# Graph transformer layer with neighbour mean, Taylor attention and top-1 experts

A Trainium2 kernel in raw Bass, and a series of changes to it. Each change is traced through the code, then its result is given.

The 625 nodes are held as five tiles of 125 rows, and five engine programs run side by side, ordered only by semaphores. DVE and ACT build one-hot source rows and step-shaped destination rows in the two buffers of `oh`, and PE multiplies them into PSUM; differences of neighbouring columns give the count matrix `AT`. In between, PE and ACT form q, k, v and the left projection, and the attention weights 1 + u + u²/2 are summed through `Square` with the denominator built from `MA`, `ks` and `blk`. Pool scatters the rows by chosen expert to `rows_sorted`, SP loads them back, and PE runs an expert on a tile only where a flag bit is set. Counting semaphores such as `oh_free`, `qkv_copied` and `acc_ready` say when a buffer or bank may be reused.

## The inputs

The reference program's inputs, by name, type and shape:

~~~text
x: float32 [625, 256]
src: int32 [20000]
dst: int32 [20000]
L0_gnn_W_l: float32 [256, 256]
L0_gnn_W_r: float32 [256, 256]
L0_gnn_b_r: float32 [256]
L0_mix_Wqkv: float32 [768, 256]
L0_mix_bqkv: float32 [768]
L0_mix_Wproj: float32 [256, 256]
L0_mix_bproj: float32 [256]
L0_mix_temperature: float32 [1, 8, 1, 1]
L0_ffn_W1: float32 [256, 1024]
L0_ffn_b1: float32 [1024]
L0_ffn_Wg: float32 [1024, 8]
L0_ffn_bg: float32 [8]
L0_ffn_Wd: float32 [8, 1024, 256]
L0_ffn_bd: float32 [8, 256]
~~~

## The kernel

This version passes the check below.

~~~python
from contextlib import ExitStack
import concourse.bass as bass
from concourse import mybir
F32 = mybir.dt.float32
F16 = mybir.dt.float16
BF16 = mybir.dt.bfloat16
I32 = mybir.dt.int32
U32 = mybir.dt.uint32
ALU = mybir.AluOpType
ACT = mybir.ActivationFunctionType
AX = mybir.AxisListType
P = 128
LN_EPS = 1e-5
NORM_EPS = 1e-12
def gps_layer(nc, x, src, dst, w_qkv, b_qkv, w_lr, b_r, w_proj, b_proj, temp,
              w1, b1, wg, bg, wd, bd, rows_sorted, out):
    N, C = x.shape
    TP = 125
    T = N // TP
    KC = C // P
    NCH = src.shape[1]
    GC = 8
    NG = NCH // GC
    OHW = TP * (T - 1) + P
    H = temp.shape[1]
    D = C // H
    HG = P // D
    SC2 = float(D) ** 0.5
    SC = SC2 ** 0.5
    HID = w1.shape[2]
    KH = HID // P
    E = bg.shape[1]
    HALF = [(0, (N + 1) // 2), ((N + 1) // 2, N)]
    HW = HALF[0][1]
    BANK = 512
    SPLIT = [(0, BANK), (BANK, N)]
    assert N == T * TP and NG * GC == NCH and NG % 2 == 0 and H == 2 * HG
    with ExitStack() as ctx:
        def sb(name, shape, dt=F32):
            return ctx.enter_context(nc.sbuf_tensor(name, shape, dt))
        def sem(name):
            return ctx.enter_context(nc.semaphore(name))
        ps = ctx.enter_context(nc.psum_tensor("ps", [P, 8, BANK], F32))
        psf = ps[:, :, :].rearrange("p b n -> p (b n)")
        x_sb = sb("x_sb", [TP, T, C])
        src_i = sb("src_i", [TP, NCH], I32)
        dst_i = sb("dst_i", [TP, NCH], I32)
        wqkv_sb = sb("wqkv_sb", [P, KC, 3 * C])
        bqkv_sb = sb("bqkv_sb", [1, 3 * C])
        wlr_sb = sb("wlr_sb", [P, KC, 2 * C])
        wproj_sb = sb("wproj_sb", [P, KC, C])
        br_sb = sb("br_sb", [TP, C])
        bproj_sb = sb("bproj_sb", [TP, C])
        temp_sb = sb("temp_sb", [TP, H])
        w1_sb = sb("w1_sb", [P, KC, HID])
        b1_sb = sb("b1_sb", [P, KH])
        wg_sb = sb("wg_sb", [P, KH, E])
        bg_sb = sb("bg_sb", [TP, E])
        wd_sb = sb("wd_sb", [P, E, KH, C])
        bd_sb = sb("bd_sb", [E, C])
        ident = sb("ident", [P, P])
        blk = sb("blk", [P, P])
        identh = sb("identh", [P, P], F16)
        node_ids = sb("node_ids", [TP, OHW], F16)
        ids_m1 = sb("ids_m1", [TP, OHW], F16)
        ones_c = sb("ones_c", [P, P])
        sc2_col = sb("sc2_col", [P, 1])
        zeros = sb("zeros", [TP, BANK], BF16)
        thr = sb("thr", [TP, T + 1])
        bits = sb("bits", [1, T])
        erank = sb("erank", [TP, E])
        src_f = sb("src_f", [TP, NCH])
        dst_f = sb("dst_f", [TP, NCH])
        half_dst = sb("half_dst", [TP, NCH])
        in_tile = sb("in_tile", [TP, T, NG])
        flag_f = sb("flag_f", [1, T, NG])
        flag_g = sb("flag_g", [1, NG])
        flags = sb("flags", [1, NG], I32)
        big = sb("big", [P, 2 * 2 * GC * OHW // 2])
        at_sb = sb("at_sb", [P, T * N])
        qk_sb = sb("qk_sb", [P, 2560])
        oh = big[0:TP, :].bitcast(BF16).rearrange("p (b w j n) -> p b w j n", b=2, w=2, j=GC)
        ge = big[0:TP, 0:(T + 1) * NCH].rearrange("p (k n) -> p k n", k=T + 1)
        inr = big[0:TP, (T + 1) * NCH:(2 * T + 1) * NCH].rearrange("p (k n) -> p k n", k=T)
        hT = big[:, 0:KH * N].rearrange("p (k n) -> p k n", k=KH)
        st = big[:, 0:H * N].bitcast(F16).rearrange("p (w h n) -> p w h n", w=2, h=H)
        qT = big[:, H * N:(H + 2) * N].rearrange("p (k n) -> p k n", k=2)
        rn = big[:, (H + 2) * N:(H + 4) * N].rearrange("p (k n) -> p k n", k=2)
        RW = rows_sorted.shape[1]
        row = sb("row", [TP, T, RW])
        x2 = row[:, :, 0:C]
        x2n = row[:, :, C:2 * C]
        selp = row[:, :, 2 * C:2 * C + E]
        node = row[:, :, 2 * C + E]
        bn = sb("bn", [TP, T, 6])
        mv = sb("mv", [TP, T, 2])
        rstd = sb("rstd", [TP, T])
        xn = x2n
        xnT = sb("xnT", [P, KC, N])
        xb = sb("xb", [TP, T, C])
        qk = qk_sb[0:TP, :].rearrange("p (t c) -> p t c", t=T)
        sq = at_sb[0:TP, 0:T * 2 * C].rearrange("p (t c) -> p t c", t=T)
        hl = row[:, :, 0:2 * C].bitcast(F16).rearrange("p t (w h i d) -> p t w h i d", w=2, h=H, i=2)
        v = sb("v", [TP, T, C])
        z = sb("z", [TP, T, C + 1])
        nrm = sb("nrm", [TP, 2, T, H])
        MA = sb("MA", [P, 2, P])
        ks = sb("ks", [P, 2])
        vs = sb("vs", [P, 2])
        NGB = 4
        g = qk_sb[0:TP, 0:NGB * 2 * HW].rearrange("p (b i n) -> p b i n", b=NGB, i=2)
        yT = sb("yT", [P, 2, N])
        uq = yT
        AT = at_sb[0:TP, :].rearrange("p (s n) -> p s n", s=T)
        cnt = sb("cnt", [TP, T])
        x2nT = xnT
        lg = sb("lg", [TP, T, E])
        mx = sb("mx", [TP, T])
        ex = sb("ex", [TP, T, E])
        se = sb("se", [TP, T])
        eq = sb("eq", [TP, T, E])
        rk = sb("rk", [TP, T])
        tri = sb("tri", [TP, TP])
        tot = sb("tot", [TP, E, T])
        inc = sb("inc", [TP, E, T])
        at_e = sb("at_e", [TP, E, T])
        pos_f = sb("pos_f", [TP, T])
        pos = sb("pos", [TP, T], U32)
        node_u = sb("node_u", [TP, T], U32)
        eflag_f = sb("eflag_f", [1, T, E])
        eflag_g = sb("eflag_g", [1, E])
        eflags = sb("eflags", [1, E], I32)
        selT = sb("selT", [E, N])
        in_e = sem("in_e")
        in_x = sem("in_x")
        in_wqkv = sem("in_wqkv")
        in_bqkv = sem("in_bqkv")
        in_wlr = sem("in_wlr")
        in_bias = sem("in_bias")
        in_wproj = sem("in_wproj")
        in_w1 = sem("in_w1")
        in_gate = sem("in_gate")
        in_wd = sem("in_wd")
        in_bd = sem("in_bd")
        pool_const = sem("pool_const")
        pool_chain = sem("pool_chain")
        dve_chain = sem("dve_chain")
        flag_rows = sem("flag_rows")
        flag_sum = sem("flag_sum")
        flags_ready = sem("flags_ready")
        oh_ready = sem("oh_ready")
        steps_ready = sem("steps_ready")
        half_ready = sem("half_ready")
        st_ps = sem("st_ps")
        A_left = sem("A_left")
        st_copied_a = sem("st_copied_a")
        st_copied_v = sem("st_copied_v")
        hl_ready = sem("hl_ready")
        oh_free = sem("oh_free")
        var_ready = sem("var_ready")
        std_ready = sem("std_ready")
        xn_ready = sem("xn_ready")
        xT_ps = sem("xT_ps")
        xT_ready = sem("xT_ready")
        qkv_ps = sem("qkv_ps")
        qkv_copied = sem("qkv_copied")
        norm_sq = sem("norm_sq")
        norm_sd = sem("norm_sd")
        scales_ready = sem("scales_ready")
        qkT_ps = sem("qkT_ps")
        qkT_copied = sem("qkT_copied")
        A_done = sem("A_done")
        A_copied = sem("A_copied")
        xb_ready = sem("xb_ready")
        m_ps = sem("m_ps")
        m_ready = sem("m_ready")
        u_ps = sem("u_ps")
        u_ready = sem("u_ready")
        n_ps = sem("n_ps")
        n_ready = sem("n_ready")
        s_ps = sem("s_ps")
        g_ready = sem("g_ready")
        g_used = sem("g_used")
        y_ready = sem("y_ready")
        rp_ps = sem("rp_ps")
        x2_ready = sem("x2_ready")
        f_ps = sem("f_ps")
        h_ready = sem("h_ready")
        lg_ps = sem("lg_ps")
        ex_in = sem("ex_in")
        ex_ready = sem("ex_ready")
        rank_in = sem("rank_in")
        rank_ps = sem("rank_ps")
        pos_ready = sem("pos_ready")
        rows_sent = sem("rows_sent")
        rows_back = sem("rows_back")
        esum_ps = sem("esum_ps")
        eflags_ready = sem("eflags_ready")
        selT_ps = sem("selT_ps")
        selT_ready = sem("selT_ready")
        bd_ps = sem("bd_ps")
        acc_ready = sem("acc_ready")
        e_ps = sem("e_ps")
        out_sent = sem("out_sent")
        AW = TP + 1
        def a_block(s, t):
            return ps[:, s, AW * t:AW * (t + 1)] if t < 4 else ps[:, 5 + s // 4, AW * (s % 4):AW * (s % 4 + 1)]
        def count_parts():
            for s in range(T):
                yield tiles(AT[:, s, 0:4 * TP]), ps[0:TP, s, 0:4 * AW].rearrange("p (t n) -> p t n", n=AW)
            yield AT[:, 0:4, 4 * TP:N], ps[0:TP, 5, 0:4 * AW].rearrange("p (t n) -> p t n", n=AW)
            yield AT[:, 4, 4 * TP:N], ps[0:TP, 6, 0:AW]
        ACT_STEPS = (4, 5)
        def wide(b):
            return psf[:, BANK * b:BANK * b + T * P].rearrange("p (t n) -> p t n", n=P)[:, :, 0:TP]
        def wide_h(b):
            return ps[:, b, :].bitcast(F16)[:, 0:T * P].rearrange("p (t n) -> p t n", n=P)[:, :, 0:TP]
        ST_BANKS = (6, 7, 4, 5)
        def tiles(row):
            return row.rearrange("p (t n) -> p t n", n=TP)
        units = [(hg, hf, m, pr) for hg in range(2) for hf in range(2) for m in range(T) for pr in range(2)]
        SLOTS = 3
        block = ctx.enter_context(nc.Block())
        @block.sync
        def _(sp):
            sp.dma_start(src_i[:, :], src).then_inc(in_e, 16)
            sp.dma_start(dst_i[:, :], dst).then_inc(in_e, 16)
            sp.dma_start(wqkv_sb[:, :, :], w_qkv).then_inc(in_wqkv, 16)
            sp.dma_start(bqkv_sb[:, :], b_qkv).then_inc(in_bqkv, 16)
            sp.dma_start(wlr_sb[:, :, :], w_lr).then_inc(in_wlr, 16)
            sp.dma_start(br_sb[:, :], b_r.partition_broadcast(TP)).then_inc(in_bias, 16)
            sp.dma_start(bproj_sb[:, :], b_proj.partition_broadcast(TP)).then_inc(in_bias, 16)
            sp.dma_start(temp_sb[:, :], temp.partition_broadcast(TP)).then_inc(in_bias, 16)
            sp.dma_start(wproj_sb[:, :, :], w_proj).then_inc(in_wproj, 16)
            sp.dma_start(w1_sb[:, :, :], w1).then_inc(in_w1, 16)
            sp.dma_start(b1_sb[:, :], b1).then_inc(in_gate, 16)
            sp.dma_start(wg_sb[:, :, :], wg).then_inc(in_gate, 16)
            sp.dma_start(bg_sb[:, :], bg.partition_broadcast(TP)).then_inc(in_gate, 16)
            sp.dma_start(bd_sb[:, :], bd).then_inc(in_bd, 16)
            for e in range(E):
                sp.dma_start(wd_sb[:, e, :, :], wd[:, e, :, :]).then_inc(in_wd, 16)
            sp.wait_ge(rows_sent, 16 * T)
            sp.dma_start(row[:, :, :], rows_sorted.rearrange("(t p) c -> p t c", p=TP)).then_inc(rows_back, 16)
        @block.gpsimd
        def _(pool):
            made = [0]
            def step(ins):
                made[0] += 1
                ins.then_inc(pool_chain, 1)
                pool.wait_ge(pool_chain, made[0])
            step(nc.gpsimd.iota(node_ids[:, :], pattern=[[1, OHW]], base=0, channel_multiplier=0,
                                allow_small_or_imprecise_dtypes=True))
            step(nc.gpsimd.iota(ids_m1[:, :], pattern=[[1, OHW]], base=-1, channel_multiplier=0,
                                allow_small_or_imprecise_dtypes=True))
            step(nc.gpsimd.iota(thr[:, :], pattern=[[TP, T + 1]], base=0, channel_multiplier=0,
                                allow_small_or_imprecise_dtypes=True))
            for t in range(T):
                step(nc.gpsimd.memset(bits[:, t:t + 1], float(2 ** t)))
            step(nc.gpsimd.memset(ones_c[:, :], 1.0))
            step(nc.gpsimd.memset(ident[:, :], 0.0))
            step(nc.gpsimd.affine_select(out=ident[:, :], in_=ident[:, :], compare_op=ALU.not_equal, fill=1.0,
                                         base=0, pattern=[[-1, P]], channel_multiplier=1))
            step(nc.gpsimd.tensor_copy(identh[:, :], ident[:, :]))
            nc.gpsimd.memset(zeros[:, :], 0.0).then_inc(pool_const, 1)
            step(nc.gpsimd.iota(erank[:, :], pattern=[[-1, E]], base=E, channel_multiplier=0,
                                allow_small_or_imprecise_dtypes=True))
            b4 = blk[:, :].rearrange("p (j d) -> p j d", d=D)
            step(nc.gpsimd.memset(blk[:, :], 1.0))
            step(nc.gpsimd.affine_select(out=b4, in_=b4, compare_op=ALU.is_ge, fill=0.0,
                                         base=0, pattern=[[-D, HG], [0, D]], channel_multiplier=1))
            step(nc.gpsimd.affine_select(out=b4, in_=b4, compare_op=ALU.is_ge, fill=0.0,
                                         base=D - 1, pattern=[[D, HG], [0, D]], channel_multiplier=-1))
            step(nc.gpsimd.memset(tri[:, :], 1.0))
            step(nc.gpsimd.affine_select(out=tri[:, :], in_=tri[:, :], compare_op=ALU.is_gt, fill=0.0,
                                         base=0, pattern=[[1, TP]], channel_multiplier=-1))
            nc.gpsimd.memset(z[:, :, C:C + 1], 1.0).then_inc(pool_const, 1)
            pool.wait_ge(in_x, 16)
            pool.wait_ge(in_bias, 48)
            step(nc.gpsimd.tensor_tensor(br_sb[:, :], br_sb[:, :], bproj_sb[:, :], ALU.add))
            for t in range(T):
                ins = nc.gpsimd.tensor_tensor(xb[:, t, :], x_sb[:, t, :], br_sb[:, :], ALU.add)
            ins.then_inc(xb_ready, 1)
            nc.gpsimd.iota(node, pattern=[[TP, T]], base=0, channel_multiplier=1,
                           allow_small_or_imprecise_dtypes=True).then_inc(pool_const, 1)
            for t in range(T):
                pool.wait_ge(scales_ready, 1)
                for w in range(2):
                    q3 = qk[:, t, w * C:(w + 1) * C].rearrange("p (h d) -> p h d", d=D)
                    ins = nc.gpsimd.tensor_tensor(q3, q3, nrm[:, w, t, :, None].broadcast_to([TP, H, D]), ALU.mult)
                step(ins)
                q4 = qk[:, t, :].rearrange("p (w h d) -> p w h d", w=2, d=D)
                for w in range(2):
                    step(nc.gpsimd.tensor_copy(hl[:, t, w, :, 0, :], q4[:, w]))
                    ins = nc.gpsimd.tensor_tensor(hl[:, t, w, :, 1, :], q4[:, w], hl[:, t, w, :, 0, :], ALU.subtract)
                ins.then_inc(hl_ready, 1)
            pool.wait_ge(pool_const, 3)
            pool.wait_ge(pos_ready, 1)
            for t in range(T):
                nc.gpsimd.indirect_dma_start(rows_sorted, bass.IndirectOffsetOnAxis(pos[:, t:t + 1], 0),
                                             row[:, t, :], None).then_inc(rows_sent, 16)
            for t in range(T):
                pool.wait_ge(acc_ready, T * E + t + 1)
                nc.gpsimd.indirect_dma_start(out, bass.IndirectOffsetOnAxis(node_u[:, t:t + 1], 0),
                                             x2[:, t, :], None).then_inc(out_sent, 16)
            pool.wait_ge(out_sent, 16 * T)
        @block.scalar
        def _(act):
            act.dma_start(x_sb[:, :, :], x.rearrange("(t p) c -> p t c", p=TP)).then_inc(in_x, 16)
            act.wait_ge(var_ready, 1)
            nc.scalar.activation(rstd[:, :], rstd[:, :], ACT.Sqrt).then_inc(std_ready, 1)
            for c in range(KC):
                act.wait_ge(xT_ps, c + 1)
                nc.scalar.copy(tiles(xnT[:, c, :]), wide(2 * c)).then_inc(xT_ready, 1)
            for t in range(T):
                act.wait_ge(qkv_ps, t + 1)
                nc.scalar.copy(qk[:, t, :], ps[0:TP, 7, :])
                nc.scalar.activation(sq[:, t, :], ps[0:TP, 7, :], ACT.Square)
                nc.scalar.copy(v[:, t, :], ps[0:TP, 4 + t % 2, 0:C])
                if t == 0:
                    act.wait_ge(pool_const, 2)
                nc.scalar.copy(z[:, t, 0:C], ps[0:TP, 4 + t % 2, C:2 * C]).then_inc(qkv_copied, 1)
            act.wait_ge(half_ready, 1)
            def steps(first, last):
                with act.Fori(first, last) as i:
                    for b in range(2):
                        act.wait_ge(oh_free, 2 * i + b + 1)
                        for j in range(ACT_STEPS[b]):
                            col = i * (2 * GC) + (b * GC + j)
                            ins = nc.scalar.activation(oh[:, b, 1, j, :], ids_m1[:, :], ACT.Sign,
                                                       bias=half_dst[:, bass.ds(col, 1)])
                        ins.then_inc(steps_ready, 1)
            steps(0, 1)
            act.wait_ge(norm_sq, 1)
            nc.scalar.activation(nrm[:, 0, :, :], nrm[:, 0, :, :], ACT.Sqrt, scale=SC2)
            nc.scalar.activation(nrm[:, 1, :, :], nrm[:, 1, :, :], ACT.Sqrt).then_inc(norm_sd, 1)
            steps(1, NG // 2)
            act.wait_ge(A_done, 1)
            for counts, sums in count_parts():
                nc.scalar.copy(counts, sums[..., 0:TP]).then_inc(A_left, 1)
            for c in range(2):
                act.wait_ge(qkT_ps, c + 1)
                nc.scalar.copy(tiles(qT[:, c, :]), wide(2 * c)).then_inc(qkT_copied, 1)
            for n in range(0, 2 * H, 2):
                act.wait_ge(st_ps, n + 1)
                nc.scalar.copy(tiles(st[:, n % 2, n // 2, :]), wide_h(ST_BANKS[n % 4])).then_inc(st_copied_a, 1)
            for u, (hg, hf, m, pr) in enumerate(units):
                lo, hi = HALF[hf]
                w = hi - lo
                act.wait_ge(s_ps, u + 1)
                if u >= NGB:
                    act.wait_ge(g_used, (u - NGB) // 2 + 1)
                b = 2 * (u % SLOTS)
                nc.scalar.activation(g[:, u % NGB, :, 0:w], ps[0:TP, b:b + 2, 0:w], ACT.Square,
                                     bias=sc2_col[0:TP, :]).then_inc(g_ready, 1)
            act.wait_ge(var_ready, 2)
            nc.scalar.activation(rstd[:, :], rstd[:, :], ACT.Sqrt).then_inc(std_ready, 1)
            for c in range(KC):
                act.wait_ge(xT_ps, KC + c + 1)
                nc.scalar.copy(tiles(x2nT[:, c, :]), wide(2 * c)).then_inc(xT_ready, 1)
            act.wait_ge(in_gate, 48)
            def hidden(again):
                for k in range(KH):
                    act.wait_ge(f_ps, again * KH + k + 1)
                    nc.scalar.activation(hT[:, k, :], psf[:, 1024 * (k % 2):1024 * (k % 2) + N], ACT.Gelu,
                                         bias=b1_sb[:, k:k + 1]).then_inc(h_ready, 1)
            hidden(0)
            act.wait_ge(ex_in, 1)
            nc.scalar.activation(ex[:, :, :], lg[:, :, :], ACT.Exp).then_inc(ex_ready, 1)
            for c in range(KC):
                act.wait_ge(xT_ps, 2 * KC + c + 1)
                nc.scalar.copy(tiles(x2nT[:, c, :]), wide(2 * c)).then_inc(xT_ready, 1)
            hidden(1)
        @block.vector
        def _(dve):
            made = [0]
            def step(ins):
                made[0] += 1
                ins.then_inc(dve_chain, 1)
                dve.wait_ge(dve_chain, made[0])
            step(nc.vector.memset(sc2_col[:, :], SC2))
            dve.wait_ge(in_e, 32)
            nc.vector.tensor_copy(src_f[:, :], src_i[:, :])
            step(nc.vector.tensor_copy(dst_f[:, :], dst_i[:, :]))
            nc.vector.tensor_scalar(half_dst[:, :], dst_f[:, :], -1.0, 0.5, ALU.mult, ALU.add).then_inc(half_ready, 1)
            dve.wait_ge(pool_chain, 3)
            step(nc.vector.tensor_tensor(ge, dst_f[:, None, :].broadcast_to([TP, T + 1, NCH]),
                                         thr[:, :, None].broadcast_to([TP, T + 1, NCH]), ALU.is_ge))
            step(nc.vector.tensor_tensor(inr, ge[:, 0:T, :], ge[:, 1:T + 1, :], ALU.subtract))
            nc.vector.tensor_reduce(in_tile[:, :, :], inr.rearrange("p k (g j) -> p k g j", j=GC),
                                    AX.X, ALU.add).then_inc(flag_rows, 1)
            dve.wait_ge(in_x, 16)
            for t in range(T):
                step(nc.vector.bn_stats(bn[:, t, :], x_sb[:, t, :]))
                step(nc.vector.bn_aggr(mv[:, t, :], bn[:, t, :]))
            nc.vector.tensor_scalar(rstd[:, :], mv[:, :, 1], LN_EPS, None, ALU.add).then_inc(var_ready, 1)
            dve.wait_ge(flag_sum, 1)
            dve.wait_ge(pool_chain, 3 + T)
            step(nc.vector.tensor_scalar(flag_f[:, :, :], ps[0:1, 6, 0:T * NG].rearrange(
                "p (k g) -> p k g", k=T), 0.0, None, ALU.is_gt))
            step(nc.vector.tensor_tensor(flag_f[:, :, :], flag_f[:, :, :],
                                         bits[:, :, None].broadcast_to([1, T, NG]), ALU.mult))
            step(nc.vector.tensor_reduce(flag_g[:, :], flag_f[:, :, :].rearrange("p k g -> p g k"),
                                         AX.X, ALU.add))
            nc.vector.tensor_copy(flags[:, :], flag_g[:, :]).then_inc(flags_ready, 1)
            dve.wait_ge(std_ready, 1)
            step(nc.vector.reciprocal(rstd[:, :], rstd[:, :]))
            for t in range(T):
                ins = nc.vector.tensor_scalar(xn[:, t, :], x_sb[:, t, :], mv[:, t, 0:1], rstd[:, t:t + 1],
                                              ALU.subtract, ALU.mult)
            ins.then_inc(xn_ready, 1)
            def fill(first, last):
                with dve.Fori(first, last) as i:
                    for b in range(2):
                        dve.wait_ge(oh_free, 2 * i + b + 1)
                        for j in range(GC):
                            col = i * (2 * GC) + (b * GC + j)
                            ins = nc.vector.tensor_scalar(oh[:, b, 0, j, :], node_ids[:, :],
                                                          src_f[:, bass.ds(col, 1)], None, ALU.is_equal)
                            if j >= ACT_STEPS[b]:
                                ins = nc.vector.tensor_scalar(oh[:, b, 1, j, :], ids_m1[:, :],
                                                              dst_f[:, bass.ds(col, 1)], 2.0, ALU.is_ge, ALU.mult)
                        ins.then_inc(oh_ready, 1)
            fill(0, 1)
            dve.wait_ge(qkv_copied, T)
            for w in range(2):
                ins = nc.vector.tensor_reduce(
                    nrm[:, w, :, :], sq[:, :, w * C:(w + 1) * C].rearrange("p t (h d) -> p t h d", d=D),
                    AX.X, ALU.add)
            ins.then_inc(norm_sq, 1)
            fill(1, 2)
            dve.wait_ge(norm_sd, 1)
            step(nc.vector.tensor_scalar(nrm[:, :, :, :], nrm[:, :, :, :], NORM_EPS, None, ALU.max))
            step(nc.vector.reciprocal(nrm[:, :, :, :], nrm[:, :, :, :]))
            dve.wait_ge(in_bias, 48)
            nc.vector.scalar_tensor_tensor(nrm[:, 0, :, :], nrm[:, 0, :, :], SC2,
                                           temp_sb[:, None, :].broadcast_to([TP, T, H]), ALU.mult, ALU.mult)
            nc.vector.tensor_scalar(nrm[:, 1, :, :], nrm[:, 1, :, :], SC, None, ALU.mult).then_inc(scales_ready, 1)
            fill(2, NG // 2)
            for n, (counts, sums) in enumerate(count_parts()):
                dve.wait_ge(A_left, n + 1)
                nc.vector.tensor_tensor(counts, sums[..., 1:AW], counts, ALU.subtract).then_inc(A_copied, 1)
            dve.wait_ge(m_ps, 1)
            for hg in range(2):
                nc.vector.tensor_tensor(MA[:, hg, :], ps[:, 4 + hg, 0:P], blk[:, :], ALU.mult)
                nc.vector.tensor_scalar(ks[:, hg:hg + 1], ps[:, 4 + hg, P:P + 1], 2 * SC2, None, ALU.mult)
                ins = nc.vector.tensor_scalar(vs[:, hg:hg + 1], ps[:, 4 + hg, P + 1:P + 2], SC2 * SC2, None, ALU.mult)
            ins.then_inc(m_ready, 1)
            dve.wait_ge(m_ready, 1)
            for n in range(1, 2 * H, 2):
                dve.wait_ge(st_ps, n + 1)
                nc.vector.tensor_copy(tiles(st[:, n % 2, n // 2, :]), wide_h(ST_BANKS[n % 4])).then_inc(st_copied_v, 1)
            for hg in range(2):
                dve.wait_ge(u_ps, hg + 1)
                nc.vector.scalar_tensor_tensor(uq[:, hg, :], psf[:, 1024 * hg:1024 * hg + N],
                                               ks[:, hg:hg + 1], qT[:, hg, :], ALU.add, ALU.mult
                                               ).then_inc(u_ready, 1)
            for hg in range(2):
                dve.wait_ge(n_ps, hg + 1)
                nc.vector.tensor_scalar(rn[:, hg, :], psf[:, 1024 * hg:1024 * hg + N],
                                        2.0 * N * SC2 * SC2, None, ALU.add).then_inc(n_ready, 1)
            dve.wait_ge(n_ready, 2)
            for hg in range(2):
                step(nc.vector.reciprocal(rn[:, hg, :], rn[:, hg, :]))
            for k in range(4):
                hg, (lo, hi) = k // 2, HALF[k % 2]
                dve.wait_ge(g_used, T * (k + 1))
                nc.vector.scalar_tensor_tensor(yT[:, hg, lo:hi], ps[:, 6 + k % 2, 0:hi - lo], vs[:, hg:hg + 1],
                                               rn[:, hg, lo:hi], ALU.add, ALU.mult).then_inc(y_ready, 1)
            dve.wait_ge(xb_ready, 1)
            for t in range(T):
                dve.wait_ge(rp_ps, t + 1)
                a = ps[0:TP, 2 * (t % 2), :]
                r = ps[0:TP, 2 * (t % 2) + 1, :]
                step(nc.vector.tensor_scalar(cnt[:, t:t + 1], a[:, C:C + 1], 2.0, None, ALU.max))
                step(nc.vector.reciprocal(cnt[:, t:t + 1], cnt[:, t:t + 1]))
                step(nc.vector.scalar_tensor_tensor(x2[:, t, :], a[:, 0:C], cnt[:, t:t + 1], xb[:, t, :],
                                                    ALU.mult, ALU.add))
                nc.vector.tensor_tensor(x2[:, t, :], x2[:, t, :], r[:, 0:C], ALU.add).then_inc(x2_ready, 1)
                dve.wait_ge(x2_ready, t + 1)
                step(nc.vector.bn_stats(bn[:, t, :], x2[:, t, :]))
                step(nc.vector.bn_aggr(mv[:, t, :], bn[:, t, :]))
            nc.vector.tensor_scalar(rstd[:, :], mv[:, :, 1], LN_EPS, None, ALU.add).then_inc(var_ready, 1)
            dve.wait_ge(std_ready, 2)
            step(nc.vector.reciprocal(rstd[:, :], rstd[:, :]))
            for t in range(T):
                ins = nc.vector.tensor_scalar(x2n[:, t, :], x2[:, t, :], mv[:, t, 0:1], rstd[:, t:t + 1],
                                              ALU.subtract, ALU.mult)
            ins.then_inc(xn_ready, 1)
            dve.wait_ge(lg_ps, 1)
            dve.wait_ge(in_gate, 48)
            step(nc.vector.tensor_tensor(lg[:, :, :], ps[0:TP, 4, 0:T * E].rearrange("p (t e) -> p t e", e=E),
                                         bg_sb[:, None, :].broadcast_to([TP, T, E]), ALU.add))
            step(nc.vector.tensor_reduce(mx[:, :], lg[:, :, :], AX.X, ALU.max))
            mxb = mx[:, :, None].broadcast_to([TP, T, E])
            nc.vector.tensor_tensor(lg[:, :, :], lg[:, :, :], mxb, ALU.subtract).then_inc(ex_in, 1)
            dve.wait_ge(ex_in, 1)
            step(nc.vector.scalar_tensor_tensor(eq[:, :, :], lg[:, :, :], 0.0,
                                                erank[:, None, :].broadcast_to([TP, T, E]),
                                                ALU.is_equal, ALU.mult))
            step(nc.vector.tensor_reduce(rk[:, :], eq[:, :, :], AX.X, ALU.max))
            nc.vector.tensor_tensor(eq[:, :, :], eq[:, :, :], rk[:, :, None].broadcast_to([TP, T, E]),
                                    ALU.is_equal).then_inc(rank_in, 1)
            dve.wait_ge(rank_in, 1)
            dve.wait_ge(ex_ready, 1)
            step(nc.vector.tensor_reduce(se[:, :], ex[:, :, :], AX.X, ALU.add))
            step(nc.vector.reciprocal(se[:, :], se[:, :]))
            nc.vector.tensor_tensor(selp, eq[:, :, :], se[:, :, None].broadcast_to([TP, T, E]), ALU.mult)
            dve.wait_ge(rank_ps, 1)
            pre = ps[0:TP, 5, 0:T * E].rearrange("p (t e) -> p e t", e=E)
            step(nc.vector.tensor_copy(tot[:, :, :], ps[0:TP, 6, 0:T * E].rearrange("p (t e) -> p e t", e=E)))
            flat = [a[:, :, :].rearrange("p e t -> p (e t)") for a in (tot, inc)]
            step(nc.vector.tensor_tensor_scan(flat[1], ones_c[0:TP, 0:T * E], flat[0], 0.0, ALU.mult, ALU.add))
            step(nc.vector.tensor_tensor(at_e[:, :, :], inc[:, :, :], tot[:, :, :], ALU.subtract))
            step(nc.vector.tensor_tensor(at_e[:, :, :], at_e[:, :, :], pre, ALU.add))
            step(nc.vector.tensor_tensor(at_e[:, :, :], at_e[:, :, :], eq[:, :, :].rearrange("p t e -> p e t"),
                                         ALU.mult))
            step(nc.vector.tensor_reduce(pos_f[:, :], at_e[:, :, :].rearrange("p e t -> p t e"), AX.X, ALU.add))
            nc.vector.tensor_copy(pos[:, :], pos_f[:, :]).then_inc(pos_ready, 1)
            dve.wait_ge(rows_back, 16)
            nc.vector.tensor_copy(node_u[:, :], node)
            dve.wait_ge(esum_ps, 1)
            step(nc.vector.tensor_scalar(eflag_f[:, :, :], ps[0:1, 4, 64:64 + T * E].rearrange(
                "p (t e) -> p t e", e=E), 0.0, None, ALU.is_gt))
            step(nc.vector.tensor_tensor(eflag_f[:, :, :], eflag_f[:, :, :],
                                         bits[:, :, None].broadcast_to([1, T, E]), ALU.mult))
            step(nc.vector.tensor_reduce(eflag_g[:, :], eflag_f[:, :, :].rearrange("p t e -> p e t"),
                                         AX.X, ALU.add))
            nc.vector.tensor_copy(eflags[:, :], eflag_g[:, :]).then_inc(eflags_ready, 1)
            dve.wait_ge(selT_ps, 1)
            nc.vector.tensor_copy(tiles(selT[:, :]), wide(5)[0:E]).then_inc(selT_ready, 1)
            for t in range(T):
                dve.wait_ge(bd_ps, t + 1)
                nc.vector.tensor_tensor(x2[:, t, :], x2[:, t, :], ps[0:TP, t, 0:C], ALU.add
                                        ).then_inc(acc_ready, 1)
            with dve.Fori(0, E) as e:
                for t in range(T):
                    dve.wait_ge(e_ps, e * T + (t + 1))
                    dve.wait_ge(acc_ready, e * T + (t + 1))
                    nc.vector.scalar_tensor_tensor(x2[:, t, :], ps[0:TP, t, 0:C],
                                                   row[:, t, bass.ds(e + 2 * C, 1)], x2[:, t, :],
                                                   ALU.mult, ALU.add).then_inc(acc_ready, 1)
        @block.tensor
        def _(pe):
            mm = nc.tensor.matmul
            pe.sem_inc(oh_free, 2)
            pe.wait_ge(pool_const, 1)
            pe.wait_ge(flag_rows, 1)
            mm(ps[0:1, 6, 0:T * NG], ones_c[0:TP, 0:1], in_tile[:, :, :].rearrange("p k g -> p (k g)"),
               start=True, stop=True).then_inc(flag_sum, 1)
            pe.wait_ge(xn_ready, 1)
            for c in range(KC):
                for t in range(T):
                    ins = nc.tensor.transpose(wide(2 * c)[:, t, :], xn[:, t, P * c:P * (c + 1)], ident[0:TP, 0:TP])
                ins.then_inc(xT_ps, 1)
            pe.wait_ge(in_wqkv, 16)
            pe.wait_ge(in_bqkv, 16)
            pe.wait_ge(in_wlr, 16)
            pe.wait_ge(xT_ready, KC)
            for t in range(T):
                if t >= 1:
                    pe.wait_ge(qkv_copied, t)
                own = slice(TP * t, TP * (t + 1))
                for c in range(KC):
                    mm(ps[0:TP, 7, :], xnT[:, c, own], wqkv_sb[:, c, 0:2 * C], start=(c == 0), stop=False)
                mm(ps[0:TP, 7, :], ones_c[0:1, 0:TP], bqkv_sb[:, 0:2 * C], start=False, stop=True)
                b = 4 + t % 2
                for c in range(KC):
                    mm(ps[0:TP, b, 0:C], xnT[:, c, own], wqkv_sb[:, c, 2 * C:3 * C], start=(c == 0), stop=False)
                mm(ps[0:TP, b, 0:C], ones_c[0:1, 0:TP], bqkv_sb[:, 2 * C:3 * C], start=False, stop=True)
                for c in range(KC):
                    ins = mm(ps[0:TP, b, C:2 * C], xnT[:, c, own], wlr_sb[:, c, 0:C], start=(c == 0),
                             stop=(c == KC - 1))
                ins.then_inc(qkv_ps, 1)
            pe.wait_ge(qkv_copied, T)
            pe.wait_ge(flags_ready, 1)
            for b in range(7):
                mm(ps[:, b, :], zeros[:, 0:P], zeros[:, :], start=True, stop=False, skip_group_check=True)
            with pe.Fori(0, NG // 2) as i:
                for b in range(2):
                    has = pe.value_load(flags[0:1, bass.ds(i * 2 + b, 1)], min_val=0, max_val=2 ** T - 1)
                    pe.wait_ge(oh_ready, 2 * i + b + 1)
                    pe.wait_ge(steps_ready, 2 * i + b + 1)
                    for t in range(T):
                        with pe.If((has >> t) & 1):
                            for j in range(GC):
                                for s in range(T):
                                    mm(a_block(s, t), oh[:, b, 0, j, TP * s:TP * s + P],
                                       oh[:, b, 1, j, TP * t:TP * (t + 1) + 1], start=False, stop=False,
                                       skip_group_check=True)
                    mm(ps[:, 6, 256:384], zeros[:, 0:P], zeros[:, 0:P], start=False, stop=False,
                       skip_group_check=True).then_inc(oh_free, 1)
            for b in range(7):
                ins = mm(ps[:, b, 0:2], zeros[:, 0:P], zeros[:, 0:2], start=False, stop=True, skip_group_check=True)
            ins.then_inc(A_done, 1)
            pe.wait_ge(hl_ready, T)
            for c in range(2):
                pe.wait_ge(A_copied, 2 * c + 2)
                for t in range(T):
                    ins = nc.tensor.transpose(wide(2 * c)[:, t, :], qk[:, t, P * c:P * (c + 1)], ident[0:TP, 0:TP])
                ins.then_inc(qkT_ps, 1)
            pe.wait_ge(pool_const, 2)
            pe.wait_ge(A_copied, T + 2)
            for hg in range(2):
                k_h = slice(C + P * hg, C + P * (hg + 1))
                for t in range(T):
                    mm(ps[:, 4 + hg, 0:P], qk[:, t, k_h], qk[:, t, k_h], start=(t == 0), stop=(t == T - 1))
                for t in range(T):
                    mm(ps[:, 4 + hg, P:P + 1], qk[:, t, k_h], ones_c[0:TP, 0:1], start=(t == 0), stop=(t == T - 1))
                for t in range(T):
                    ins = mm(ps[:, 4 + hg, P + 1:P + 2], v[:, t, P * hg:P * (hg + 1)], ones_c[0:TP, 0:1],
                             start=(t == 0), stop=(t == T - 1))
            ins.then_inc(m_ps, 1)
            for n in range(2 * H):
                h, w = n // 2, n % 2
                if n == 2:
                    pe.wait_ge(m_ready, 1)
                if n >= 4:
                    pe.wait_ge(st_copied_v if n % 2 else st_copied_a, (n - 4) // 2 + 1)
                for t in range(T):
                    parts = [(0, 0, 2 * D), (2 * D, D, 2 * D), (3 * D, 0, D)] if w else [(0, 0, 2 * D), (2 * D, 0, 2 * D)]
                    both = hl[:, t, w, h].rearrange("p i d -> p (i d)")
                    for at, lo, hi in parts:
                        ins = nc.tensor.transpose(wide_h(ST_BANKS[n % 4])[at:at + hi - lo, t, :], both[:, lo:hi],
                                                  identh[0:TP, 0:TP])
                ins.then_inc(st_ps, 1)
            pe.wait_ge(qkT_copied, 2)
            for hg in range(2):
                for lo, hi in SPLIT:
                    ins = mm(psf[:, 1024 * hg + lo:1024 * hg + hi], MA[:, hg, :], qT[:, hg, lo:hi],
                             start=True, stop=True)
                ins.then_inc(u_ps, 1)
            for hg in range(2):
                pe.wait_ge(u_ready, hg + 1)
                for lo, hi in SPLIT:
                    ins = mm(psf[:, 1024 * hg + lo:1024 * hg + hi], blk[:, :], uq[:, hg, lo:hi],
                             start=True, stop=True)
                ins.then_inc(n_ps, 1)
            pe.wait_ge(n_ready, 2)
            pe.wait_ge(st_copied_a, H)
            pe.wait_ge(st_copied_v, H)
            def scores(u):
                hg, hf, m, pr = units[u]
                lo, hi = HALF[hf]
                if u >= SLOTS:
                    pe.wait_ge(g_ready, u - SLOTS + 1)
                for i in range(2):
                    h = HG * hg + 2 * pr + i
                    ins = mm(ps[0:TP, 2 * (u % SLOTS) + i, 0:hi - lo], st[:, 1, h, TP * m:TP * (m + 1)],
                             st[:, 0, h, lo:hi], start=True, stop=True)
                ins.then_inc(s_ps, 1)
            def values(u2):
                hg, hf, m, _ = units[2 * u2]
                lo, hi = HALF[hf]
                k = 2 * hg + hf
                pe.wait_ge(g_ready, 2 * u2 + 2)
                if m == 0 and k >= 2:
                    pe.wait_ge(y_ready, k - 1)
                for pr in range(2):
                    for i in range(2):
                        h = 2 * pr + i
                        ins = mm(ps[D * h:D * (h + 1), 6 + k % 2, 0:hi - lo],
                                 v[:, m, P * hg + D * h:P * hg + D * (h + 1)],
                                 g[:, (2 * u2 + pr) % NGB, i, 0:hi - lo], start=(m == 0), stop=(m == T - 1),
                                 tile_position=(0, D * h), skip_group_check=True)
                ins.then_inc(g_used, 1)
            U2 = len(units) // 2
            scores(0)
            scores(1)
            for u2 in range(U2):
                if u2 + 1 < U2:
                    scores(2 * u2 + 2)
                    scores(2 * u2 + 3)
                values(u2)
            pe.wait_ge(g_ready, len(units))
            pe.wait_ge(y_ready, 4)
            pe.wait_ge(in_wproj, 16)
            for t in range(T):
                if t >= 2:
                    pe.wait_ge(x2_ready, t - 1)
                own = slice(TP * t, TP * (t + 1))
                b = 2 * (t % 2)
                for s in range(T):
                    mm(ps[0:TP, b, 0:C + 1], AT[:, s, own], z[:, s, :], start=(s == 0), stop=(s == T - 1))
                for c in range(KC):
                    mm(ps[0:TP, b + 1, 0:C], xnT[:, c, own], wlr_sb[:, c, C:2 * C], start=(c == 0), stop=False)
                for c in range(KC):
                    ins = mm(ps[0:TP, b + 1, 0:C], yT[:, c, own], wproj_sb[:, c, :], start=False,
                             stop=(c == KC - 1))
                ins.then_inc(rp_ps, 1)
            def hidden(again):
                for c in range(KC):
                    for t in range(T):
                        ins = nc.tensor.transpose(wide(2 * c)[:, t, :], x2n[:, t, P * c:P * (c + 1)],
                                                  ident[0:TP, 0:TP])
                    ins.then_inc(xT_ps, 1)
                if again:
                    selp2 = row[:, :, 2 * C:2 * C + E]
                    for t in range(T):
                        ins = mm(ps[0:1, 4, 64 + E * t:64 + E * (t + 1)], ones_c[0:TP, 0:1], selp2[:, t, :],
                                 start=True, stop=True)
                    ins.then_inc(esum_ps, 1)
                    for t in range(T):
                        ins = nc.tensor.transpose(wide(5)[0:E, t, :], selp2[:, t, :], ident[0:TP, 0:TP])
                    ins.then_inc(selT_ps, 1)
                pe.wait_ge(xT_ready, (2 + again) * KC)
                for k in range(KH):
                    if k >= 2:
                        pe.wait_ge(h_ready, again * KH + k - 1)
                    for lo, hi in SPLIT:
                        for c in range(KC):
                            ins = mm(psf[:, 1024 * (k % 2) + lo:1024 * (k % 2) + hi],
                                     w1_sb[:, c, P * k:P * (k + 1)], x2nT[:, c, lo:hi],
                                     start=(c == 0), stop=(c == KC - 1))
                    ins.then_inc(f_ps, 1)
            pe.wait_ge(xn_ready, 2)
            pe.wait_ge(in_w1, 16)
            hidden(0)
            pe.wait_ge(in_gate, 48)
            pe.wait_ge(h_ready, KH)
            for t in range(T):
                for k in range(KH):
                    ins = mm(ps[0:TP, 4, E * t:E * (t + 1)], hT[:, k, TP * t:TP * (t + 1)], wg_sb[:, k, :],
                             start=(k == 0), stop=(k == KH - 1))
            ins.then_inc(lg_ps, 1)
            pe.wait_ge(rank_in, 1)
            sel = eq[:, :, :].rearrange("p t e -> p (t e)")
            mm(ps[0:TP, 5, 0:T * E], tri[:, :], sel, start=True, stop=True)
            mm(ps[0:TP, 6, 0:T * E], ones_c[0:TP, 0:TP], sel, start=True, stop=True).then_inc(rank_ps, 1)
            pe.wait_ge(rows_back, 16)
            hidden(1)
            pe.wait_ge(h_ready, 2 * KH)
            pe.wait_ge(selT_ready, 1)
            pe.wait_ge(in_bd, 16)
            for t in range(T):
                mm(ps[0:TP, t, 0:C], selT[:, TP * t:TP * (t + 1)], bd_sb[:, :],
                   start=True, stop=True).then_inc(bd_ps, 1)
            pe.wait_ge(in_wd, 16 * E)
            pe.wait_ge(eflags_ready, 1)
            with pe.Fori(0, E) as e:
                has = pe.value_load(eflags[0:1, bass.ds(e, 1)], min_val=0, max_val=2 ** T - 1)
                for t in range(T):
                    pe.wait_ge(acc_ready, e * T + (t + 1))
                    with pe.If((has >> t) & 1):
                        for k in range(KH):
                            ins = mm(ps[0:TP, t, 0:C], hT[:, k, TP * t:TP * (t + 1)],
                                     wd_sb[:, bass.ds(e, 1), k, :], start=(k == 0), stop=(k == KH - 1))
                        ins.then_inc(e_ps, 1)
                    with pe.Else():
                        mm(ps[0:TP, t, 0:C], zeros[:, 0:TP], zeros[:, 0:C], start=True, stop=True).then_inc(e_ps, 1)
_OUT = (625, 256)
def kernel(**inputs):
    import numpy as np
    import concourse.bacc as bacc
    from concourse.bass_utils import run_bass_kernel_spmd
    a = {k: np.asarray(v) for k, v in inputs.items()}
    def rows(w, k):
        return np.ascontiguousarray(w.reshape(k, 128, -1).transpose(1, 0, 2))
    tp = 125
    arrays = {
        "x": np.ascontiguousarray(a["x"]),
        "src": np.ascontiguousarray(a["src"].reshape(-1, tp).T),
        "dst": np.ascontiguousarray(a["dst"].reshape(-1, tp).T),
        "w_qkv": rows(a["L0_mix_Wqkv"].T, 2),
        "b_qkv": a["L0_mix_bqkv"].reshape(1, -1),
        "w_lr": rows(np.concatenate([a["L0_gnn_W_l"].T, a["L0_gnn_W_r"].T], axis=1), 2),
        "b_r": a["L0_gnn_b_r"].reshape(1, -1),
        "w_proj": rows(a["L0_mix_Wproj"].T, 2),
        "b_proj": a["L0_mix_bproj"].reshape(1, -1),
        "temp": a["L0_mix_temperature"].reshape(1, -1),
        "w1": rows(a["L0_ffn_W1"], 2),
        "b1": np.ascontiguousarray(a["L0_ffn_b1"].reshape(8, 128).T),
        "wg": rows(a["L0_ffn_Wg"], 8),
        "bg": a["L0_ffn_bg"].reshape(1, -1),
        "wd": np.ascontiguousarray(a["L0_ffn_Wd"].reshape(8, 8, 128, 256).transpose(2, 0, 1, 3)),
        "bd": np.ascontiguousarray(a["L0_ffn_bd"]),
    }
    nc = bacc.Bacc("TRN2", target_bir_lowering=False, num_devices=1)
    args = [nc.dram_tensor(f"in_{n}", v.shape, mybir.dt.from_np(v.dtype), kind="ExternalInput").ap()
            for n, v in arrays.items()]
    out = nc.dram_tensor("out_0", _OUT, F32, kind="ExternalOutput").ap()
    rows_sorted = nc.dram_tensor("rows_sorted", (625, 521), F32, kind="Internal").ap()
    gps_layer(nc, *args, rows_sorted, out)
    r = run_bass_kernel_spmd(nc, [{f"in_{n}": v for n, v in arrays.items()}], core_ids=[0])
    return r.results[0]["out_0"]
~~~

## The check

Each version is built for the chip and then run in the instruction-level simulator with its race detector on. The run must end, and the outputs must be finite and agree with the reference within bounds. A version can fail by a data race (a PSUM bank conflict among them), a semaphore race, a deadlock, NaN or inf, wrong values, a read of memory that it has not written, or a refusal by the build. The simulator fills memory that was never written with NaN and refuses most reads of bytes that still belong to an earlier tile.

## Change 1, to the kernel above

~~~diff
--- before.py
+++ after.py
@@ -19,7 +19,7 @@
     T = N // TP
     KC = C // P
     NCH = src.shape[1]
-    GC = 8
+    GC = 10
     NG = NCH // GC
     OHW = TP * (T - 1) + P
     H = temp.shape[1]
@@ -56,7 +56,13 @@
         b1_sb = sb("b1_sb", [P, KH])
         wg_sb = sb("wg_sb", [P, KH, E])
         bg_sb = sb("bg_sb", [TP, E])
-        wd_sb = sb("wd_sb", [P, E, KH, C])
+        WD = E * KH * C
+        OH = 2 * 2 * GC * OHW // 2
+        BIG = 2 * KH * N
+        LATE = -(-(OH - BIG) // (KH * C))
+        mem = sb("mem", [P, WD + BIG])
+        wd_sb = mem[:, 0:WD].rearrange("p (e k c) -> p e k c", e=E, k=KH)
+        big = mem[:, WD:WD + BIG]
         bd_sb = sb("bd_sb", [E, C])
         ident = sb("ident", [P, P])
         blk = sb("blk", [P, P])
@@ -76,10 +82,9 @@
         flag_f = sb("flag_f", [1, T, NG])
         flag_g = sb("flag_g", [1, NG])
         flags = sb("flags", [1, NG], I32)
-        big = sb("big", [P, 2 * 2 * GC * OHW // 2])
         at_sb = sb("at_sb", [P, T * N])
         qk_sb = sb("qk_sb", [P, 2560])
-        oh = big[0:TP, :].bitcast(BF16).rearrange("p (b w j n) -> p b w j n", b=2, w=2, j=GC)
+        oh = mem[0:TP, WD + BIG - OH:WD + BIG].bitcast(BF16).rearrange("p (b w j n) -> p b w j n", b=2, w=2, j=GC)
         ge = big[0:TP, 0:(T + 1) * NCH].rearrange("p (k n) -> p k n", k=T + 1)
         inr = big[0:TP, (T + 1) * NCH:(2 * T + 1) * NCH].rearrange("p (k n) -> p k n", k=T)
         hT = big[:, 0:KH * N].rearrange("p (k n) -> p k n", k=KH)
@@ -210,7 +215,7 @@
                 yield tiles(AT[:, s, 0:4 * TP]), ps[0:TP, s, 0:4 * AW].rearrange("p (t n) -> p t n", n=AW)
             yield AT[:, 0:4, 4 * TP:N], ps[0:TP, 5, 0:4 * AW].rearrange("p (t n) -> p t n", n=AW)
             yield AT[:, 4, 4 * TP:N], ps[0:TP, 6, 0:AW]
-        ACT_STEPS = (4, 5)
+        ACT_STEPS = (5, 6)
         def wide(b):
             return psf[:, BANK * b:BANK * b + T * P].rearrange("p (t n) -> p t n", n=P)[:, :, 0:TP]
         def wide_h(b):
@@ -238,6 +243,8 @@
             sp.dma_start(bg_sb[:, :], bg.partition_broadcast(TP)).then_inc(in_gate, 16)
             sp.dma_start(bd_sb[:, :], bd).then_inc(in_bd, 16)
             for e in range(E):
+                if e == E - LATE:
+                    sp.wait_ge(A_done, 1)
                 sp.dma_start(wd_sb[:, e, :, :], wd[:, e, :, :]).then_inc(in_wd, 16)
             sp.wait_ge(rows_sent, 16 * T)
             sp.dma_start(row[:, :, :], rows_sorted.rearrange("(t p) c -> p t c", p=TP)).then_inc(rows_back, 16)
@@ -313,8 +320,8 @@
                 nc.scalar.copy(tiles(xnT[:, c, :]), wide(2 * c)).then_inc(xT_ready, 1)
             for t in range(T):
                 act.wait_ge(qkv_ps, t + 1)
-                nc.scalar.copy(qk[:, t, :], ps[0:TP, 7, :])
-                nc.scalar.activation(sq[:, t, :], ps[0:TP, 7, :], ACT.Square)
+                nc.scalar.copy(qk[:, t, :], ps[0:TP, 6 + t % 2, :])
+                nc.scalar.activation(sq[:, t, :], ps[0:TP, 6 + t % 2, :], ACT.Square)
                 nc.scalar.copy(v[:, t, :], ps[0:TP, 4 + t % 2, 0:C])
                 if t == 0:
                     act.wait_ge(pool_const, 2)
@@ -557,12 +564,12 @@
             pe.wait_ge(in_wlr, 16)
             pe.wait_ge(xT_ready, KC)
             for t in range(T):
-                if t >= 1:
-                    pe.wait_ge(qkv_copied, t)
+                if t >= 2:
+                    pe.wait_ge(qkv_copied, t - 1)
                 own = slice(TP * t, TP * (t + 1))
                 for c in range(KC):
-                    mm(ps[0:TP, 7, :], xnT[:, c, own], wqkv_sb[:, c, 0:2 * C], start=(c == 0), stop=False)
-                mm(ps[0:TP, 7, :], ones_c[0:1, 0:TP], bqkv_sb[:, 0:2 * C], start=False, stop=True)
+                    mm(ps[0:TP, 6 + t % 2, :], xnT[:, c, own], wqkv_sb[:, c, 0:2 * C], start=(c == 0), stop=False)
+                mm(ps[0:TP, 6 + t % 2, :], ones_c[0:1, 0:TP], bqkv_sb[:, 0:2 * C], start=False, stop=True)
                 b = 4 + t % 2
                 for c in range(KC):
                     mm(ps[0:TP, b, 0:C], xnT[:, c, own], wqkv_sb[:, c, 2 * C:3 * C], start=(c == 0), stop=False)
@@ -577,11 +584,11 @@
                 mm(ps[:, b, :], zeros[:, 0:P], zeros[:, :], start=True, stop=False, skip_group_check=True)
             with pe.Fori(0, NG // 2) as i:
                 for b in range(2):
-                    has = pe.value_load(flags[0:1, bass.ds(i * 2 + b, 1)], min_val=0, max_val=2 ** T - 1)
+                    has = pe.value_load(flags[0:1, bass.ds(i * 2 + b, 1)])
                     pe.wait_ge(oh_ready, 2 * i + b + 1)
                     pe.wait_ge(steps_ready, 2 * i + b + 1)
                     for t in range(T):
-                        with pe.If((has >> t) & 1):
+                        with pe.If((has & (1 << t)) != 0):
                             for j in range(GC):
                                 for s in range(T):
                                     mm(a_block(s, t), oh[:, b, 0, j, TP * s:TP * s + P],
@@ -737,10 +744,10 @@
             pe.wait_ge(in_wd, 16 * E)
             pe.wait_ge(eflags_ready, 1)
             with pe.Fori(0, E) as e:
-                has = pe.value_load(eflags[0:1, bass.ds(e, 1)], min_val=0, max_val=2 ** T - 1)
+                has = pe.value_load(eflags[0:1, bass.ds(e, 1)])
                 for t in range(T):
                     pe.wait_ge(acc_ready, e * T + (t + 1))
-                    with pe.If((has >> t) & 1):
+                    with pe.If((has & (1 << t)) != 0):
                         for k in range(KH):
                             ins = mm(ps[0:TP, t, 0:C], hT[:, k, TP * t:TP * (t + 1)],
                                      wd_sb[:, bass.ds(e, 1), k, :], start=(k == 0), stop=(k == KH - 1))
~~~

GC becomes 10, `oh` overlays the tail of `wd_sb` inside `mem`, the last LATE expert loads wait on `A_done`, the q/k matmuls alternate banks 6 and 7, and flag bits are tested by mask without load bounds. Two things are to be checked: whether `oh` overlaps only `wd_sb` experts loaded after `A_done`, and whether bank `6 + t % 2` is always drained before PE rewrites it.

`WD` is 16,384 floats, `BIG` 10,000 and `OH` 2 × 2 × 10 × 628 // 2 = 12,560, so `oh` starts at float 13,824 of `mem`. An expert takes 2,048 floats: number 5 ends at 12,287, and numbers 6 and 7 span 12,288 to 16,383. `LATE` rounds 2,560 / 2,048 up to 2, so SP meets `sp.wait_ge(A_done, 1)` at e = 6. PE waits on `oh_ready` and `steps_ready` for every buffer, and `A_done` sits on a matmul behind every read of `oh`; the Trainium skill's page "TensorE: Matmul & The Clock Gate" says that matmuls complete in program order. Both overlapped experts load after the last use of `oh`.

From tile 2 on, tile t's bank `6 + t % 2` was last used by tile t − 2. ACT, a strict FIFO, increments `qkv_copied` on the `z` copy behind both reads of that bank, so `pe.wait_ge(qkv_copied, t - 1)` covers tiles 0 to t − 2. DVE reads the flag sums in bank 6 before raising `xn_ready`, which PE awaits before tile 0, and bank 7 has no use before tile 1.

Verdict: it passes the check.

Result: the version passed the check.

## Change 2, to the kernel above

~~~diff
--- before.py
+++ after.py
@@ -471,7 +471,7 @@
                 dve.wait_ge(rp_ps, t + 1)
                 a = ps[0:TP, 2 * (t % 2), :]
                 r = ps[0:TP, 2 * (t % 2) + 1, :]
-                step(nc.vector.tensor_scalar(cnt[:, t:t + 1], a[:, C:C + 1], 2.0, None, ALU.max))
+                step(nc.vector.tensor_scalar(cnt[:, t:t + 1], a[:, C:C + 1], 1.0, None, ALU.max))
                 step(nc.vector.reciprocal(cnt[:, t:t + 1], cnt[:, t:t + 1]))
                 step(nc.vector.scalar_tensor_tensor(x2[:, t, :], a[:, 0:C], cnt[:, t:t + 1], xb[:, t, :],
                                                     ALU.mult, ALU.add))
@@ -542,7 +542,6 @@
         @block.tensor
         def _(pe):
             mm = nc.tensor.matmul
-            pe.sem_inc(oh_free, 2)
             pe.wait_ge(pool_const, 1)
             pe.wait_ge(flag_rows, 1)
             mm(ps[0:1, 6, 0:T * NG], ones_c[0:TP, 0:1], in_tile[:, :, :].rearrange("p k g -> p (k g)"),
@@ -575,6 +574,7 @@
             pe.wait_ge(flags_ready, 1)
             for b in range(7):
                 mm(ps[:, b, :], zeros[:, 0:P], zeros[:, :], start=True, stop=False, skip_group_check=True)
+            pe.sem_inc(oh_free, 2)
             with pe.Fori(0, NG // 2) as i:
                 for b in range(2):
                     has = pe.value_load(flags[0:1, bass.ds(i * 2 + b, 1)], min_val=0, max_val=2 ** T - 1)
~~~

The floor applied to `cnt` goes from 2.0 to 1.0, and the PE's initial `sem_inc` of `oh_free` moves to just before the edge loop. Two things are to be checked: whether the neighbour mean is right for every degree given the scale of the counts in `AT`, and whether every wait PE meets before `sem_inc` can be satisfied before `fill` and `steps` write `oh`.

An ACT step row is −1 or +1 from `ACT.Sign`, and a DVE step row is 0 or 2 from `ALU.is_ge, ALU.mult`; both rise by 2 at column dst + 1. Subtracting neighbouring sums leaves twice the edge count in `AT`, and column `C` of `z` is 1.0, so `a[:, C:C + 1]` is twice the degree: 0, 2, 4 and so on. From degree 1 upward the value is at least 2 and neither floor acts. At degree 0 the row `a[:, 0:C]` is zero, and zero times the reciprocal of 1.0 is zero. The mean is right for every degree.

Before `pe.sem_inc(oh_free, 2)` PE waits on `pool_const`, `flag_rows`, `xn_ready`, three loads that SP issues ahead of any wait of its own, `xT_ready`, `qkv_copied` up to 5 and `flags_ready`. DVE raises its three above `fill(0, 1)`. ACT raises `xT_ready` and all five `qkv_copied` above `steps(0, 1)`. Pool brings `pool_const` to 2 before it waits on anything outside its own chain. Every wait is met without a write to `oh`, and the two credits then open both buffers.

Verdict: it passes the check.

Result: the version passed the check.

## Change 3, on top of change 1

~~~diff
--- before.py
+++ after.py
@@ -19,7 +19,7 @@
     T = N // TP
     KC = C // P
     NCH = src.shape[1]
-    GC = 10
+    GC = 8
     NG = NCH // GC
     OHW = TP * (T - 1) + P
     H = temp.shape[1]
~~~

GC goes from 10 back to 8, while the `mem` overlay, the `LATE` formula and `ACT_STEPS` of (5, 6) are kept. Two things are to be checked: whether the recomputed `LATE` covers every `wd_sb` expert that `oh` overlaps, and whether (5, 6) still divides the `GC` step rows of each buffer completely between ACT and DVE.

With `GC` = 8, `OH` is 2 × 2 × 8 × 628 // 2 = 10,048 floats against a `BIG` of 10,000, so `oh` reaches 48 floats below `big`, starting at float 16,336 of `mem`. Expert 7 occupies floats 14,336 to 16,383 and expert 6 ends at 14,335, so only expert 7 is touched. `LATE` is 48 / 2,048 rounded up, which is 1, and SP meets `sp.wait_ge(A_done, 1)` at e = 7, directly before that load. PE raises `A_done` on a matmul issued behind the whole edge loop, and it has waited on `oh_ready` and `steps_ready` for every buffer. All writes and reads of `oh` precede the load of expert 7.

`ACT_STEPS` is (5, 6). For b = 0 ACT writes step rows 0 to 4 and DVE, under `if j >= ACT_STEPS[b]`, rows 5 to 7; for b = 1 the shares are rows 0 to 5 and rows 6 to 7. The sums 5 + 3 and 6 + 2 both equal 8, so PE reads no unwritten row and none is written twice.

Verdict: it passes the check.

Result: the version passed the check.

## Change 4, to the kernel above

~~~diff
--- before.py
+++ after.py
@@ -581,7 +581,7 @@
                     pe.wait_ge(oh_ready, 2 * i + b + 1)
                     pe.wait_ge(steps_ready, 2 * i + b + 1)
                     for t in range(T):
-                        with pe.If((has >> t) & 1):
+                        with pe.If((has & (1 << t)) != 0):
                             for j in range(GC):
                                 for s in range(T):
                                     mm(a_block(s, t), oh[:, b, 0, j, TP * s:TP * s + P],
@@ -737,10 +737,10 @@
             pe.wait_ge(in_wd, 16 * E)
             pe.wait_ge(eflags_ready, 1)
             with pe.Fori(0, E) as e:
-                has = pe.value_load(eflags[0:1, bass.ds(e, 1)], min_val=0, max_val=2 ** T - 1)
+                has = pe.value_load(eflags[0:1, bass.ds(e, 1)])
                 for t in range(T):
                     pe.wait_ge(acc_ready, e * T + (t + 1))
-                    with pe.If((has >> t) & 1):
+                    with pe.If((has & (1 << t)) != 0):
                         for k in range(KH):
                             ins = mm(ps[0:TP, t, 0:C], hT[:, k, TP * t:TP * (t + 1)],
                                      wd_sb[:, bass.ds(e, 1), k, :], start=(k == 0), stop=(k == KH - 1))
~~~

Both `pe.If` conditions test the flag bit by a mask compared with zero, and the `eflags` load loses its bounds while the `flags` load keeps them. Two things are to be checked: whether `(has & (1 << t)) != 0` builds and selects bit t on the bounded `flags` value, and whether the same condition does so on the unbounded `eflags` value.

A `flags` value is the sum over t of a 0 or 1 from `ALU.is_gt` times `bits`, that is, times 1, 2, 4, 8 or 16. It lies between 0 and 31, which agrees with the bounds kept on that load. `1 << t` is a Python constant of at most 16, and the mask leaves either 0 or 2 to the power t, so comparing with zero is true exactly when bit t is set. Mask and comparison act on a loaded register value and are lowered to register operations, as the shift was. PE loads the value after `pe.wait_ge(flags_ready, 1)`.

`eflags` is built by the same steps from the column sums of `selp`, so its values also lie between 0 and 31 and the same condition picks bit t. They lie inside the bounds that the edit drops. Here `has` feeds only `pe.If`; the weight slice uses the loop index in `bass.ds(e, 1)`, so no address depends on the range. Both branches still increment `e_ps` once, as DVE's wait needs.

Verdict: it passes the check.

Result: the version passed the check.

## Change 5, to the kernel above

~~~diff
--- before.py
+++ after.py
@@ -19,7 +19,7 @@
     T = N // TP
     KC = C // P
     NCH = src.shape[1]
-    GC = 8
+    GC = 10
     NG = NCH // GC
     OHW = TP * (T - 1) + P
     H = temp.shape[1]
~~~

GC goes from 8 to 10, which changes the number of edge groups and enlarges `big`, with nothing else altered. Two things are to be checked: whether the larger `big` fits in the SBUF partition beside `wd_sb` and the other tensors, and whether `NCH` divides by 10 into an even `NG`.

`big` has 2 * 2 * 10 * 628 // 2 = 12,560 floats, or 50,240 bytes per partition, where `GC` = 8 gave 40,192. Leaving out every tensor sized by `NCH` or `NG`, the tensors ahead of `big` take 103,040 bytes, of which `wd_sb` is 65,536. `big` brings this to 153,280, and `at_sb` through `vs` add 55,080, for 208,360. Next comes `yT = sb("yT", [P, 2, N])` with 2 × 625 × 4 = 5,000 bytes, for 213,360. The Trainium skill's page "SBUF — State Buffer" leaves 224 − 16, about 208 KiB, usable, which is about 212,800 bytes. There is no room for `yT`, even with `src_f`, `in_tile` and their like counted as nothing.

`NCH` is `src.shape[1]`, and the assert's `NG * GC == NCH and NG % 2 == 0` asks for a multiple of 20. It stands above the first `sb` call, so meeting it only carries the build on to the allocations. No value of `NCH` makes the sum smaller than the one above. The kernel above builds with 207,636 bytes outside the tensors sized by `NCH` or `NG`, which cost it 26 bytes per unit of `NCH`, so `NCH` is at most about 200; being a multiple of 16 there and, if the assert is met, of 20 here, it is 80 or 160. At 24.8 bytes per unit those tensors then fit in the about 4,450 bytes left after `vs`, so the build stops at `yT`, before any instruction is emitted.

Verdict: the build refuses it.

Result: the version was refused by the build.

~~~text
AssertionError: ran out of SBUF while allocating tensor yT (dt.float32[128, 2, 625]); need 5000B, have 280B (base=229064, top=229344)
  line 782, in kernel: gps_layer(nc, *args, rows_sorted, out)
  line 112, in gps_layer: yT = sb("yT", [P, 2, N])
  line 40, in sb: return ctx.enter_context(nc.sbuf_tensor(name, shape, dt))
~~~
